# A change to a kernel

A Trainium2 kernel in raw Bass. Each change is traced through the code before it is run; then its result is given, and at the end why.

## The inputs

The reference program's inputs, by name, type and shape:

~~~text
x: float32 [16, 56, 128]
ctx_1024: float32 [16, 1500, 128]
mask_Bx1xSxS2_if1: int32 [16, 1, 56, 1500]
g_xattn: float32 [2]
g_ffn: float32 [2]
L0_xattn_Wv: float32 [8, 8]
L0_xattn_Wk: float32 [8, 8]
L0_xattn_Wq: float32 [8, 8]
L0_xattn_Wo: float32 [128, 128]
L0_xattn_bo: float32 [128]
L0_ffn_gate_w: float32 [128, 8]
L0_ffn_sh_gate: float32 [128, 256]
L0_ffn_sh_up: float32 [128, 256]
L0_ffn_sh_down: float32 [256, 128]
L0_ffn_rt_gate: float32 [8, 128, 256]
L0_ffn_rt_up: float32 [8, 128, 256]
L0_ffn_rt_down: float32 [8, 256, 128]
L1_xattn_Wq: float32 [1024, 128]
L1_xattn_bq: float32 [1024]
L1_xattn_Wkv: float32 [2048, 128]
L1_xattn_bkv: float32 [2048]
L1_xattn_Wo: float32 [128, 1024]
L1_xattn_bo: float32 [128]
L1_ffn_w_gate: float32 [512, 128]
L1_ffn_w_up: float32 [512, 128]
L1_ffn_w_down: float32 [128, 512]
~~~

## The kernel

This version passes the check below. Parts that the changes do not touch are left out, as marked.

~~~python
import concourse.bass as bass
from concourse import mybir
from contextlib import ExitStack
import math
import struct
F32 = mybir.dt.float32
F16 = mybir.dt.float16
BF16 = mybir.dt.bfloat16
I32 = mybir.dt.int32
ALU = mybir.AluOpType
ACT = mybir.ActivationFunctionType
AX = mybir.AxisListType
def wait(engine, semaphore, value):
    if not isinstance(value, int) or value > 0:
        engine.wait_ge(semaphore, value)
def flamingo_kernel(nc, x, ctx_in, mask, g_xattn, g_ffn,
                    wv0, wk0, wq0, wo0, bo0, gate_w, sh_gate, sh_up, sh_down, rt_gate, rt_up, rt_down,
                    wq1, bq1, wkv1, bkv1, wo1, bo1, w_gate, w_up, w_down, out):
    B, S, E = x.shape
    S2 = ctx_in.shape[1]
    H = 16
    D0 = E // H
    D1 = wq1.shape[0] // H
    KC = 12
    KP = S2 // KC
    ROWS = H * S
# ... lines 27 to 30 left out
    HG = H // G
# ... lines 32 to 35 left out
    NP = KC // 2
# ... lines 37 to 40 left out
    KS = 33 + 2 * D0
    HP = H // 2
    T1 = ROWS // 128
    UC = KC // 2
    NE = gate_w.shape[1]
    INNER0 = sh_gate.shape[1]
# ... lines 47 to 56 left out
    LAST = B // 2 - 1
    EARLY = (B - 2) * S // 128
    ctx = ExitStack()
    with ctx:
# ... lines 61 to 63 left out
        def sem(name):
            if name not in sems:
                sems[name] = ctx.enter_context(nc.semaphore(name))
            return sems[name]
        ident = sb("ident", [128, 128])
        ident16 = sb("ident16", [128, 128], F16)
        ones_f = sb("ones_f", [128, 128])
        half_neg = sb("half_neg", [128, TT])
        head_of = sb("head_of", [128, H])
        inverse_row = sb("inverse_row", [4, 128])
        row_of = sb("row_of", [RT, H // 2, S], BF16)
        negc = sb("negc", [RT, 4], F16)
        unfold = sb("unfold", [128, 4])
        none_valid = sb("none_valid", [RT, 1], F16)
        part_max = sb("part_max", [128, T0, 2])
        expert_id = sb("expert_id", [128, NE])
        expert_row = sb("expert_row", [NE, NE, 128], F16)
# ... lines 81 to 91 left out
        gate_w_sb = sb("gate_w_sb", [128, NE])
        g_w = sb("g_w", [128, NE + 1, INNER0])
        u_w = sb("u_w", [128, NE + 1, INNER0])
        warm = sb("warm", [128, 1])
        q_bias = sb("q_bias", [128, H])
# ... lines 97 to 101 left out
        one_hot_t = sb("one_hot_t", [NE, NTOK], F16)
# ... lines 103 to 118 left out
        c_in = [sb(f"c_in{p}", [KP, KC, E]) for p in range(2)]
# ... lines 120 to 129 left out
        at = [0]
        def carve(shape, dt=F32):
# ... lines 132 to 135 left out
            t = region[0:shape[0], at[0]:at[0] + words]
            at[0] += words
            assert at[0] <= REGION, at[0]
# ... lines 139 to 144 left out
        q0 = carve([64 + KS, B, HP // 2, 2, 64], F16)
        c_stack = [carve([64 + KS, HP // 2, KC, 128], F16) for _ in range(2)]
        scores_end = at[0]
# ... lines 148 to 151 left out
        assert at[0] <= B * ROWS
        u0 = carve([128, 2, 2, R0])
        out0_w = carve([128, 4, 128])
        c_sum = [carve([KP, 8, 32]) for _ in range(2)]
        any_row = [carve([KP, S]) for _ in range(2)]
        u_raw = [carve([128, R0]) for _ in range(2)]
# ... lines 158 to 160 left out
        split_at = B * ROWS + H * 128
        c_split0 = carve([128, KC, 2, G, 32], F16)
        c_t0 = carve([128, 2, KC, 128], F16)
        mask_flat = [carve([RT, S2 + 4], BF16) for _ in range(2)]
        mask_bias = [m[:, 0:S2].rearrange("q (c k) -> q c k", c=KC) for m in mask_flat]
        before_p0 = at[0]
        p0 = carve([KP, KC, HALF_ROWS])
        after_p0 = at[0]
        c_pv = [carve([KP, KC, 8, 32]) for _ in range(2)]
        sum_6 = carve([KP, 6, E])
        spread_w = carve([128, 4, 32])
        q_now = [carve([64 + KS, HP // 2, 2, 64], F16) for _ in range(2)]
        at[0] = before_p0
        a_heads = carve([128, HP, 2, 64])
        v_heads = carve([128, 4, 128])
        w8 = carve([128, 3, D0])
# ... lines 177 to 179 left out
        assert at[0] <= after_p0
        at[0] = 0
        wo1_t = carve([128, 8, 128])
        d_w = carve([128, NE + 1, IC, 128])
        g_split = carve([128, NE + 1, 2, INNER0], F16)
        u_split = carve([128, NE + 1, 2, INNER0], F16)
        d_split = carve([128, NE + 1, 2, IC, 128], F16)
        assert at[0] <= scores_end
        at[0] = 0
        q1 = carve([128, 2, B, ROWS], F16)
        out1_w = carve([128, H, 128])
        assert at[0] == split_at
        carve([128, KC, 2, E], F16)
        c_keep1 = [carve([128, KC, 2, E], F16)[0:KP],
                   g_w[:].rearrange("p e i -> p (e i)")[0:KP, 0:KC * E].bitcast(F16)
                   .rearrange("p (c n e) -> p c n e", c=KC, n=2)]
        c_t1 = [carve([128, 2, KC, 128], F16) for _ in range(2)]
        GROUPS1 = [(0, 4), (4, T1)]
        before_p1 = at[0]
        p1 = [carve([128, 2, KC, 128 * (b - a)], F16) for a, b in GROUPS1]
        u1 = carve([128, 2, ROWS])
        at[0] = before_p1
        a1_w = carve([128, H, 128])
        xs_split = carve([128, 2, NTOK], F16)
        xn_split = carve([128, 2, NTOK], F16)
        x_exp = [carve([128, 2, 512], F16) for _ in range(2)]
        hot_mask = [carve([128, 512], F16) for _ in range(2)]
        silu0 = carve([128, 2, 512])
        act0 = carve([128, 2, 512])
        act_split = [carve([128, 2, 512], F16) for _ in range(3)]
        g_flat, u_flat = (w[:].rearrange("p e i -> p (e i)") for w in (g_w, u_w))
# ... lines 211 to 213 left out
        halves1 = [t.bitcast(F16).rearrange("p (n c k) -> p n c k", n=2, c=KC)
                   for t in (u_flat[:, tern_words:tern_words + KC * 128], wg_sb[:].rearrange("p n j h -> p (n j h)"))]
        w_tern, w_tern_t = (t.bitcast(BF16).rearrange("p (n j h) -> p n j h", n=3, j=JC)
                            for t in (g_flat[:, words:words + words // 2], u_flat[:, 0:words // 2]))
        at[0] = 0
        xq = carve([128, TT, E], BF16)
        xq_t = carve([128, TT, 128], BF16)
        hq = carve([128, 2, INNER1], BF16)
        hq_t = carve([128, 2, JC, 128], BF16)
        silu1 = carve([128, 2, INNER1])
# ... lines 224 to 229 stand in the diff
        T_BANK = 6
        def score_banks1(par, t):
            first = 3 * ((t + par) % 2)
            return bank[:, first:first + 3, 0:4 * KP]
        def pair(u):
            return bank[:, 3 + 2 * (u % 2):5 + 2 * (u % 2), :]
        def pair_flat(u, dt=F32):
            t = pair(u).rearrange("p a b -> p (a b)")
            return t if dt is F32 else t.bitcast(dt)
# ... lines 239 to 247 stand in the diff
        def wait_ring0(pe, b, par, *what):
            k, at_b, at_par = RING0.index(what) - 2, b, par
            while True:
                if k < 0:
                    k, at_b, at_par = k + len(RING0), b - 1, 1 - par
                fixed = isinstance(at_b, int)
                if fixed and at_b < 0:
                    pe.wait_ge(sem(f"ct_done0_{k % 2}"), 2)
                    return
                kind, n = RING0[k][:2]
                if fixed and (kind == "spread" and at_b == 0 or kind == "prep" and at_b >= B - 2 or kind == "s" and at_b == B
                              or kind == "neg" and n == 1 and at_b == B - 1):
                    k -= 2
                    continue
                if kind == "s":
                    pe.wait_ge(sem("exp0"), at_b * (2 * NP) + (NP * n + RING0[k][2] + 1))
                elif kind == "prep":
                    pe.wait_ge(sem(f"ct_done0_{n}"), at_b + 3)
                elif kind == "spread":
                    pe.wait_ge(sem("inv0"), at_b * 2 + (n - 1))
                    if n == 0 and at_par == 1 and not (fixed and at_b < 3):
                        pe.wait_ge(sem("block_done0"), at_b - 1)
                else:
                    pe.wait_ge(sem("neg_row0"), at_b * 2 + (n + 2))
                    if n == 1:
                        pe.wait_ge(sem("any_row0"), at_b + 2)
                return
        def wait_apart(engine, name, *waits):
            for semaphore, count in waits:
                wait(engine, semaphore, count)
            engine.sem_inc(sem(f"passed_{name}"), 1)
        def batches(engine, body):
            body(0, 0, True, False)
            body(1, 1, False, False)
            with engine.Fori(1, LAST) as i:
                body(i * 2, 0, False, False)
                body(i * 2 + 1, 1, False, False)
            body(B - 2, 0, False, False)
            body(B - 1, 1, False, True)
        def per_use(b, par, n):
            if isinstance(b, int):
                return ((b - par) // 2 + 1) * n
            return (b - par) * (n // 2) + n
# ... lines 291 to 304 left out
        def load(engine, name, pairs):
            for dst, src in pairs:
                few = src.shape[-1] * src.shape[0] <= 1024 or len(src.shape) == 2 and src.shape[1] <= 8
                engine.dma_start(dst, src, allow_slow_non_contiguous=few).then_inc(sem(name), 16)
        def sync_load_context(sp, b, par):
            wait_apart(sp, "sp", (sem("low0"), b - 1))
            wait_apart(sp, "sp", (sem("c_sum0"), b - 1))
            sp.dma_start(c_in[par][:], ctx_in[b].rearrange("(p c) e -> p c e", c=KC)).then_inc(sem(f"ctx_in0_{par}"), 16)
        def sync_load_mask(sp, b):
# ... lines 314 to 329 stand in the diff
        def sync_split_out(sp, b):
            wait_apart(sp, "sp", (sem("low0"), b + 1))
            sp.dma_start(split_rows[b], c_split0[0:KP].rearrange("p c n g d -> p c n (g d)")).then_inc(sem("split_out0"), 16)
        def sync_turned_out(sp, b):
            wait_apart(sp, "sp", (sem("ct_done0_1"), b + 1))
            sp.dma_start(turned_rows[b], c_t0).then_inc(sem("turned_out0"), 16)
        def sync_turned_in(sp, b, par, n):
            if n == 0:
                wait_apart(sp, "sp", (sem("scores1"), (b - 1) * T1))
            sp.dma_start(c_t1[par][:, n], turned_rows[b, :, n]).then_inc(sem("turned_in1"), 16)
        def sync_keep(sp, b, par, third):
            if third == 0:
                wait_apart(sp, "sp", (sem("pv_done1"), 4 * (b - 1)))
            part = slice(4 * third, 4 * third + 4)
# ... lines 344 to 346 left out
        def sync_turn1(sp, b, par, t):
            grp = 0 if t < GROUPS1[1][0] else 1
            first = GROUPS1[grp][0]
            if t == first:
                wait_apart(sp, "sp", (sem("pv_done1"), 4 * (b - 1) + 2 * grp + 2))
            wait_apart(sp, "sp", (sem("low_done1"), b * T1 + t + 1))
            sp.dma_start_transpose(p1[grp][:, 1, :, 128 * (t - first):128 * (t - first + 1)],
# ... lines 354 to 357 left out
            wait_apart(sp, "sp", (sem("inverse_row1"), 2 * b + grp + 1))
# ... lines 359 to 362 left out
            wait_apart(sp, "sp", (sem("inverse_out1"), (2 * b + grp + 1) * 16))
            wait_apart(sp, "sp", (sem("u_scaled1"), 2 * b + grp))
# ... lines 365 to 368 left out
        def _(sp):
            load(sp, "in_x", [(x_tok[:], x.rearrange("b s e -> (b s) e").rearrange("(t p) e -> p t e", p=128))])
            for n, w in enumerate((wq0, wk0, wv0)):
                sp.dma_start(w8[:, n, :], w.unsqueeze(0).broadcast_to((H, D0, D0))).then_inc(sem("in_w8"), 16)
            load(sp, "in_w0", [(wo0_sb[:], wo0), (bo0_col[:], bo0.rearrange("(e o) -> e o", o=1))])
            sync_load_context(sp, 0, 0)
            sp.wait_ge(sem("mask_gap"), 1)
            sync_load_mask(sp, 0)
# ... lines 377 to 387 stand in the diff
                    kv = wkv1.rearrange("(k two part d) e -> two part d k e", two=2, part=2, d=D1)
# ... lines 389 to 408 stand in the diff
                bq = bq1.rearrange("(k two p) -> two p k", two=2, p=D1)
                bkv = bkv1.rearrange("(k two part d) -> two part d k", two=2, part=2, d=D1)
                sp.wait_ge(sem("const_0"), 10)
                load(sp, "in_w1", [(bq1_pad[0:64, :, 0], bq[0]), (bq1_pad[64:128, :, 1], bq[1]),
                                   (bo1_col[:], bo1.rearrange("(e o) -> e o", o=1))])
                for two in range(2):
                    load(sp, "in_bv", [(bv1_col[64 * two:64 * two + 64], bkv[two, 1])])
                load(sp, "in_wf", [(wg_sb[:, 0], w_gate.rearrange("(j p) h -> p j h", p=128)),
                                   (wg_sb[:, 1], w_up.rearrange("(j p) h -> p j h", p=128)),
# ... lines 418 to 428 stand in the diff
            load(sp, "in_down0", [
                (d_w[:, 0:NE].rearrange("p e c h -> p (e c) h"), rt_down.rearrange("e (c p) h -> p (e c) h", p=128)),
                (d_w[:, NE], sh_down.rearrange("(c p) h -> p c h", p=128))])
            sp.wait_ge(sem("projected0"), B)
            for n in range(2):
                sync_turned_in(sp, 0, 0, n)
            sp.wait_ge(sem("w_tern"), 3)
            for third in range(2):
                sync_keep(sp, 0, 0, third)
            def layer1(b, par, first, last):
                sync_keep(sp, b, par, 2)
                for t in range(T1):
                    sync_turn1(sp, b, par, t)
                    if t == 1 and not first:
                        sync_inverse_out1(sp, b - 1, 1 - par, 1)
                    if t == 2 and not first:
# ... lines 445 to 453 left out
            batches(sp, layer1)
# ... lines 455 to 467 left out
        def pool_high1(pool, b, par, t):
            wait_apart(pool, "pool", (sem("exp_done1"), b * T1 + t + 1), (sem("turned_high1"), 2 * (b * T1 + t - 1)))
            pool.tensor_copy(halves1[(t + par) % 2][:, 0, :, 0:KP], e_row[(t + par) % 2][:].rearrange("p (c k) -> p c k", c=KC))\
                .then_inc(sem("high_done1"), 1)
        @block.gpsimd
        def _(pool):
# ... lines 474 to 482 left out
            pool.affine_select(out=head_of[:], in_=head_of[:], compare_op=ALU.is_ge, fill=0.0, base=0,
                               pattern=[[-D0, H]], channel_multiplier=1).then_inc(sem("const"), 1)
            pool.affine_select(out=spread_w[:], in_=spread_w[:], compare_op=ALU.not_equal, fill=1.0, base=0,
                               pattern=[[-32, 4], [0, 32]], channel_multiplier=1).then_inc(sem("const"), 1)
            pool.affine_select(out=row_of[:], in_=row_of[:], compare_op=ALU.not_equal, fill=1.0, base=0,
                               pattern=[[0, H // 2], [-1, S]], channel_multiplier=1).then_inc(sem("const"), 1)
            pool.wait_ge(sem("const"), 6)
            pool.affine_select(out=head_of[:], in_=head_of[:], compare_op=ALU.is_ge, fill=0.0, base=D0 - 1,
                               pattern=[[D0, H]], channel_multiplier=-1).then_inc(sem("const"), 1)
            pool.affine_select(out=row_of[:], in_=row_of[:], compare_op=ALU.not_equal, fill=1.0, base=-64,
                               pattern=[[0, H // 2], [-1, S]], channel_multiplier=1).then_inc(sem("const"), 1)
# ... lines 494 to 506 left out
            for p in range(2):
                pool.memset(c_pv[p][:, :, :, 0:1], 1.0).then_inc(sem("pv_const"), 1)
                pool.memset(c_sum[p][:, :, 0:1], float(KC)).then_inc(sem("pv_const"), 1)
            def split0(b, par):
                wait_apart(pool, "pool", (sem(f"ctx_in0_{par}"), per_use(b, par, 16)), (sem("ct_turned0"), 2 * b),
                           (sem("split_out0"), 16 * b))
                source = c_in[par][:].rearrange("p c (g d) -> p c g d", g=G)
                high, low = c_split0[0:KP, :, 0], c_split0[0:KP, :, 1]
                pool.tensor_copy(high, source).then_inc(sem("high0"), 1)
                pool.wait_ge(sem("high0"), b + 1)
                pool.tensor_tensor(low, source, high, ALU.subtract).then_inc(sem("low0"), 1)
            def mask0(b, par):
                wait_apart(pool, "pool", (sem("mask_in"), (b + 1) * 32), (sem("part_max0"), 2 * T0 * (b - 1)),
                           (sem("st0"), (b - 1) * (2 * NP)))
                pool.tensor_scalar(mask_bias[par][:], mask_in.rearrange("q (p c) -> q c p", c=KC),
                                   0.0, NEG, ALU.is_equal, ALU.mult).then_inc(sem("mask_done"), 1)
            def context_pv0(b, par):
                wait_apart(pool, "pool", (sem(f"ctx_in0_{par}"), per_use(b, par, 16)), (sem("pv_done0"), 2 * (b - 1)),
# ... lines 525 to 535 left out
                                   sum_3[:, 2, :].rearrange("p (j d) -> p j d", d=16), ALU.add).then_inc(sem("c_sum0"), 1)
            def divide0(b, par, h):
                pool.wait_ge(sem("inv0"), b * 2 + (h + 1))
                if par == 0 and h == 0 and not (isinstance(b, int) and b < 2):
                    pool.wait_ge(sem("projected0"), b)
                pool.tensor_tensor(u0[:, par, h, :], u_raw[h][:], inv_b[:], ALU.mult).then_inc(sem("u_done0"), 1)
            split0(0, 0)
            mask0(0, 0)
            split0(1, 1)
# ... lines 545 to 554 stand in the diff
                    context_pv0(b + 1, 1 - par)
                    context_sum0(b + 1, 1 - par)
                if not first:
                    divide0(b - 1, 1 - par, 1)
                if isinstance(b, int) and b >= B - 2:
                    pool.wait_ge(sem("in_ffn0"), 16 * 5)
                    w = (g_w, u_w)[b - (B - 2)]
                    pool.tensor_scalar(w[:], w[:], W_SCALE, None, ALU.mult).then_inc(sem("gu_scaled"), 1)
            batches(pool, layer0)
            divide0(B - 1, 1, 0)
            divide0(B - 1, 1, 1)
            def low_weights(third):
                part = slice(3 * third, 3 * third + 3)
                for n, (w, split) in enumerate(((g_w, g_split), (u_w, u_split))):
# ... lines 569 to 591 left out
            def layer1(b, par, first, last):
                for t in range(T1):
                    pool_high1(pool, b, par, t)
            batches(pool, layer1)
# ... lines 596 to 603 left out
        def pe_block_turn(pe, ready, tiles, where, name="block_ready"):
            pe.wait_ge(sem(name), ready)
            for t in tiles:
                pe.transpose(where(t), block_t[:, 128 * t:128 * (t + 1)], ident[:]).then_inc(sem("block_turned"), 1)
        def pe_norm_half(pe, tiles):
            pe.wait_ge(sem("ln_norm"), TT * 2 + tiles[-1] + 1)
            for t in tiles:
                pe.transpose(in_bank_7(t), x_norm[:, t, :], ident[:]).then_inc(sem("ln_turned"), 1)
# ... lines 612 to 618 stand in the diff
                             c_stack[par][low:low + KS, t % 4, 4 * k:4 * k + 4, 0:KP], start=True, stop=True)
            if k != 0:
                last.then_inc(sem("scores0"), 1)
        def pe_neg0(pe, b, par, h, place):
            pe.wait_ge(sem("negc0"), b * 2 + (h + 1))
            for t in range(4):
                last = pe.matmul(place[:, 0, R0 * t:R0 * (t + 1)].rearrange("p (o s) -> p o s", o=2),
                                 negc[:, t:t + 1].broadcast_to((RT, 128)),
# ... lines 627 to 631 left out
        def pe_st0(pe, b, par, h, i, rows=None):
# ... lines 633 to 636 left out
            low = 64 * h
            into = ring0("s", h, i)
            def masks(n):
                c = 2 * i + n
                pe.matmul(into[:, n, 0:HALF_ROWS], mask_flat[par][low:low + S, KP * c:KP * c + 128],
                          row_of[low:low + S].rearrange("p h s -> p (h s)"), start=True, stop=False)
            def scores(n, pairs):
                for g in pairs:
                    last = pe.matmul(into[:, n, R0 * g:R0 * (g + 1)].rearrange("p (o s) -> p o s", o=2),
                                     c_stack[par][low:low + KS, g, 2 * i + n, :], q_now[par][low:low + KS, g, :, 0:S],
# ... lines 647 to 658 left out
            scores(1, range(4)).then_inc(sem("st0"), 1)
        def pe_pv0(pe, b, par, h, i):
            if i == 0:
                wait(pe, sem("u_raw0"), b * 2 + h)
                pe.wait_ge(sem("c_sum0"), b + 1)
                pe.wait_ge(sem("any_row0"), b + 1)
            pe.wait_ge(sem("exp0"), b * (2 * NP) + (NP * h + i + 1))
# ... lines 666 to 669 left out
            if i == NP - 1:
# ... lines 671 to 676 left out
            pe.wait_ge(sem("u_raw0"), b * 2 + (h + 1))
            pe.matmul(place[:, 0, 0:R0], spread_w[:].rearrange("p a b -> p (a b)"), u_raw[h][:], start=True, stop=True)\
                .then_inc(sem("spread0"), 1)
        def pe_proj0(pe, b, place):
            pe.wait_ge(sem("u_done0"), b * 2)
# ... lines 682 to 685 left out
        def pe_prep0(pe, b, n, place):
            pe.wait_ge(sem("low0"), b + 1)
            if isinstance(b, int) and b == 0 and n == 0:
                pe.wait_ge(sem("const"), 3)
            into = place.rearrange("p a b -> p (a b)").bitcast(F16)
            for c in range(KC):
                last = pe.transpose(into[:, 128 * c:128 * (c + 1)],
                                    c_split0[:, c, n].rearrange("p g d -> p (g d)"), ident16[:])
            last.then_inc(sem("ct_turned0"), 1)
        def projected1():
            return bank[:, T_BANK, 0:2 * S]
        def turned_half1():
            return bank[:, T_BANK, :].bitcast(F16)[:, 0:UC * 128]
        def pe_turn1(pe, b, par, t, u, after_proj=False):
# ... lines 700 to 704 left out
            if isinstance(b, int) and b == B - 1 and t in (3, 4) and u == 0:
# ... lines 706 to 710 left out
        def pe_proj1(pe, b):
            pe.wait_ge(sem("u_scaled1"), b * 2)
            for h in range(H):
                last = pe.matmul(projected1().rearrange("p (b s) -> p b s", b=2),
                                 out1_w[:, h, :], u1[:, :, S * h:S * (h + 1)], start=(h == 0), stop=(h == H - 1))
# ... lines 716 to 718 left out
        def pe_inverse1(pe, b, par, grp):
            a, z = GROUPS1[grp]
            pe.wait_ge(sem("inv_done1"), b * T1 + z)
            pe.wait_ge(sem("high_copied1"), 2 * (b * T1 + (T1 - 1 if grp == 1 and not (isinstance(b, int) and b == B - 1)
                                                            else T1 if grp == 1 else 3)))
            if grp == 0 and isinstance(b, int) and b == B - 1:
# ... lines 725 to 736 left out
        def pe_pv1(pe, b, par, grp, first, end):
            a, z = GROUPS1[grp]
            cols = 128 * (z - a)
            if first == 0:
# ... lines 741 to 744 left out
                if grp == 0:
                    pe.wait_ge(sem(f"kept1_{par}"), per_use(b, par, 48))
            for c in range(first, end):
                for cl, pl in ((0, 0), (0, 1), (1, 0)):
                    last = pe.matmul(bank[:, U_BANK, 0:cols], c_keep1[par][:, c, cl, :], p1[grp][0:KP, pl, c, :],
                                     start=(c == 0 and cl + pl == 0), stop=(c == KC - 1 and cl == 1))
                if c in (UC - 1, KC - 1):
                    last.then_inc(sem("pv_done1"), 1)
        @block.tensor
        def _(pe):
# ... lines 755 to 762 left out
            for n in range(2 * H):
                h, half = n // 2, n % 2
                if n >= 3:
                    pe.wait_ge(sem("q0_low"), n - 2)
                low = 64 * (h // 8)
                pe.matmul(bank[low:low + 64, n % 3, 0:HALF], a_heads[:, h // 2, h % 2],
# ... lines 769 to 777 left out
                if n == 12:
                    pe.wait_ge(sem("w0_sb"), 2)
                    for k in range(2):
                        pe_prep0(pe, 0, k, pair(k))
            pe.wait_ge(sem("q0_low"), 2 * H)
            pe.wait_ge(sem("const_set"), 3)
            pe.wait_ge(sem("stack_const"), 64)
# ... lines 785 to 790 left out
            pe_prep0(pe, 1, 0, pair(0))
            pe.wait_ge(sem("ct_done0_1"), 1)
            pe_prep0(pe, 1, 1, pair(1))
            def layer0(b, par, first, last):
                for h in range(2):
                    before = (b, par, 0) if h == 1 else (b - 1, 1 - par, 1)
                    after = (b, par, 1) if h == 0 else (b + 1, 1 - par, 0)
                    has_before, has_after = h == 1 or not first, h == 0 or not last
                    for i in range(NP):
                        if has_before and i >= 2:
                            pe_pv0(pe, *before, i)
                        rows = None
# ... lines 803 to 811 stand in the diff
                            if h == 0 and par == 1 and not (isinstance(b, int) and b < 3):
                                pe_proj0(pe, b - 1, ring0("spread", h))
                    pe_pv0(pe, b, par, h, 0)
                    if has_after:
                        wait_ring0(pe, b, par, "neg", h)
                        pe_neg0(pe, *after, ring0("neg", h))
                    pe_pv0(pe, b, par, h, 1)
            batches(pe, layer0)
            wait_ring0(pe, B, 0, "spread", 0)
            pe_spread0(pe, B - 1, 0, ring0("spread", 0))
            for i in range(2, NP):
                pe_pv0(pe, B - 1, 1, 1, i)
            pe.wait_ge(sem("exp0"), B * 2 * NP)
            pe_spread0(pe, B - 1, 1, ring0("spread", 1))
            pe_proj0(pe, B, ring0("spread", 1))
            pe_block_turn(pe, 1, range(TT), in_banks_56)
            pe.wait_ge(sem("in_w1"), 16 * 9)
            pe.wait_ge(sem("in_bv"), 16 * 2)
            for n in range(8):
                last = pe.transpose(bank[:, 3 + n // 4, 128 * (n % 4):128 * (n % 4 + 1)], wo1_sb[:, n, :], ident[:])
            last.then_inc(sem("w1_turned"), 1)
            def heads4(two, k, n, lhs, rhs, name):
                rows = slice(64 * two, 64 * two + 64)
                for j in range(4):
# ... lines 836 to 848 left out
            pe.wait_ge(sem("in_ffn0"), 16 * 5)
            pe.wait_ge(sem("ln_t"), 4)
            for t in range(TT):
                last = pe.matmul(bank[:, 2, NE * t:NE * (t + 1)], x_norm_t[:, 128 * t:128 * (t + 1)],
                                 gate_w_sb[:], start=True, stop=True)
# ... lines 854 to 891 left out
            for k in range(8):
                last = pe.matmul(bank[:, 7, H:H + 1], wo1_t[:, k, :], bv1_col[:, k:k + 1], start=(k == 0), stop=(k == 7))
            last.then_inc(sem("w1_bias"), 1)
            pe.wait_ge(sem("xs_t"), 4)
            for m in range(UNITS0):
# ... lines 897 to 909 left out
                for w, at in ((g_split, 0), (u_split, 1)):
                    for wl, xl in ((0, 0), (0, 1), (1, 0)):
                        moving = x_exp[(half * NE + e) % 2][:, xl, 0:z - a] if e < NE else xn_split[:, xl, a:z]
                        last = pe.matmul(bank[:, 1 + 2 * (m % 2) + at, 0:z - a], w[:, e, wl, 128 * ic:128 * (ic + 1)], moving,
# ... lines 914 to 934 left out
            for n in range(2 * H):
                h, half = n % H, n // H
# ... lines 937 to 941 left out
                if n == H:
# ... lines 943 to 948 left out
            pe.wait_ge(sem("q1_low"), 2 * H)
            pe_scores1(pe, 0, 0, 0)
            def layer1(b, par, first, last):
                for t in range(T1):
                    if t < T1 - 1:
                        pe_scores1(pe, b, par, t + 1)
                    elif not last:
                        pe_scores1(pe, b + 1, 1 - par, 0)
                    turn = (b, par, t - 1) if t > 0 else (b - 1, 1 - par, T1 - 1)
                    has_turn = not (first and t == 0)
                    proj = t == T1 - 1 and par == 0 and not first
                    if t >= 5:
                        product = (b, par, 0, 3 * (t - 5), 3 * (t - 4))
                    elif t < 2:
# ... lines 963 to 965 left out
                    has_product = t >= 5 or not first
                    middle = product[4] if t == 1 else product[3] + (3 if t in (0, 4) else 2)
                    if t == 0 and not first:
# ... lines 969 to 974 left out
                    if t == 4 or t == 0 and not first:
# ... lines 976 to 979 left out
                    elif has_turn:
# ... lines 981 to 992 left out
            batches(pe, layer1)
            pe_turn1(pe, B - 1, 1, T1 - 1, 0)
            pe_pv1(pe, B - 1, 1, 0, 6, KC)
            pe_turn1(pe, B - 1, 1, T1 - 1, 1)
            pe_inverse1(pe, B - 1, 1, 1)
            pe_pv1(pe, B - 1, 1, 1, 0, KC)
# ... lines 999 to 1042 left out
        def act_exp0(act, b, par, h, i):
            act.wait_ge(sem("st0"), b * (2 * NP) + (NP * h + i + 1))
            act.activation(p0[:, 2 * i:2 * i + 2, :], ring0("s", h, i)[0:KP, :, 0:HALF_ROWS], ACT.Exp, scale=SCALE0)\
                .then_inc(sem("exp0"), 1)
        def act_u0(act, b, par, h):
            act.wait_ge(sem("pv_done0"), b * 2 + (h + 1))
            if not (isinstance(b, int) and b == 0):
                act.wait_ge(sem("spread0"), b * 2 + (h - 1))
                act.wait_ge(sem("u_done0"), b * 2 + (h - 1))
            act.copy(u_raw[h][:], bank[:, U_BANK, 0:R0]).then_inc(sem("u_raw0"), 1)
# ... lines 1053 to 1066 left out
        def act_high1(act, b, par, t, u):
            grp = 0 if t < GROUPS1[1][0] else 1
            at = t - GROUPS1[grp][0]
            act.wait_ge(sem("turned_high1"), 2 * (b * T1 + t) + u + 1)
            if at == 0:
                wait(act, sem("pv_done1"), 4 * (b - 1) + 2 * grp + u + 1)
            act.copy(p1[grp][:, 0, UC * u:UC * (u + 1), 128 * at:128 * (at + 1)],
# ... lines 1074 to 1079 left out
        def act_context0(act, b, par, n, place):
            act.wait_ge(sem("ct_turned0"), 2 * b + n + 1)
            if not (isinstance(b, int) and b == 0):
                act.wait_ge(sem("turned_out0"), 16 * b)
            act.copy(c_t0[:, n].rearrange("p c k -> p (c k)"),
                     place.rearrange("p a b -> p (a b)").bitcast(F16)[:, 0:KC * 128]).then_inc(sem(f"ct_done0_{n}"), 1)
        @block.scalar
        def _(act):
            def load_table(function):
                act.activation(warm[:], ones_f[:, 0:1], function).then_inc(sem("warm"), 1)
            load(act, "in_gates", [(gates[:, 0:2], g_xattn.rearrange("(o n) -> o n", o=1).broadcast_to((128, 2))),
# ... lines 1091 to 1097 left out
            for n in range(2 * H):
                h, half = n // 2, n % 2
                act.wait_ge(sem("q0_made"), n + 1)
                low, g = 64 * (h // 8), h % 8 // 2
                act.copy(q0[low:low + KS, 8 * half:8 * half + 8, g, h % 2, 0:S],
                         bank[low:low + KS, n % 3, 0:HALF].rearrange("p (b s) -> p b s", s=S)).then_inc(sem("q0_high"), 1)
                if n == 10:
                    act.wait_ge(sem("w0_made"), 3)
                    act.copy(out0_w[:].rearrange("p a e -> p (a e)"), bank[:, 4, :]).then_inc(sem("w0_sb"), 1)
            load_table(ACT.Exp)
            def layer0(b, par, first, last):
                for h in range(2):
                    for i in range(NP):
# ... lines 1111 to 1118 stand in the diff
                act_context0(act, 1, 1, n, pair(n))
            batches(act, layer0)
            act_u0(act, B - 1, 1, 1)
            def gu_high(third):
                part = slice(3 * third, 3 * third + 3)
                for w, split in ((g_w, g_split), (u_w, u_split)):
                    act.copy(split[:, part, 0, :], w[:, part, :]).then_inc(sem("gu_high"), 1)
            act.wait_ge(sem("gu_scaled"), 2)
            act.wait_ge(sem("st0"), B * 2 * NP)
            gu_high(0)
            gu_high(1)
            act_block0(act, B, ring0("spread", 1))
# ... lines 1131 to 1151 left out
            for third in range(3):
                part = slice(3 * third, 3 * third + 3)
# ... lines 1154 to 1191 left out
            act.activation(q_bias[:], bank[:, 7, 0:H], ACT.Copy, scale=SCALE1).then_inc(sem("bias1"), 1)
            act.activation(bias1[:], bank[:, 7, H:H + 1], ACT.Identity, bias=bo1_col[:]).then_inc(sem("bias1"), 1)
# ... lines 1194 to 1213 left out
            for n in range(2 * H):
                h, half = n % H, n // H
                if n == H:
# ... lines 1217 to 1224 left out
            def layer1(b, par, first, last):
                for t in range(T1):
                    if t == 0 and not first:
# ... lines 1228 to 1231 left out
                    has_turn = not (first and t == 0)
                    proj = t == T1 - 1 and par == 0 and not first
                    if proj:
                        act_block1(act, b)
                    elif has_turn:
# ... lines 1237 to 1239 left out
                    elif not last:
# ... lines 1241 to 1246 left out
            batches(act, layer1)
# ... lines 1248 to 1287 left out
        def dve_residual(dve, turned, gate, tiles, where):
            dve.wait_ge(sem("block_turned"), turned)
# ... lines 1290 to 1302 left out
        def dve_neg0(dve, b, par, h, place):
            dve.wait_ge(sem("part_max0"), 2 * (b * T0 + (4 * h + 4)))
            tiles = slice(4 * h, 4 * h + 4)
# ... lines 1306 to 1313 left out
            row = slice(64 * h + 32, 64 * h + 33)
# ... lines 1315 to 1319 left out
        def dve_inv0(dve, b, h, place):
            dve.wait_ge(sem("spread0"), b * 2 + (h + 1))
            if not (isinstance(b, int) and b == 0 and h == 0):
                dve.wait_ge(sem("u_done0"), b * 2 + h)
            dve.reciprocal(inv_b[:], place[:, 0, 0:R0]).then_inc(sem("inv0"), 1)
        def dve_context(dve, halves):
            for n in halves:
                dve.wait_ge(sem("ct_turned0"), n + 1)
                dve.tensor_copy(c_t0[:, n].rearrange("p c k -> p (c k)"),
                                pair_flat(n, F16)[:, 0:KC * 128]).then_inc(sem(f"ct_done0_{n}"), 1)
# ... lines 1330 to 1348 left out
        def dve_low1(dve, b, par, t):
            dve.wait_ge(sem("high_done1"), b * T1 + t + 1)
            if not (isinstance(b, int) and b == 0 and t < 2):
# ... lines 1352 to 1354 left out
            dve.tensor_tensor(half[:, 1, :, 0:KP], e_row[(t + par) % 2][:].rearrange("p (c k) -> p c k", c=KC),
                              half[:, 0, :, 0:KP], ALU.subtract).then_inc(sem("low_done1"), 1)
        @block.vector
        def _(dve):
            fold_twice = struct.unpack("<f", struct.pack("<I", 0x54005400))[0]
            dve.memset(block_t[0:1, 0:KC * 64], fold_twice).then_inc(sem("const_set"), 1)
# ... lines 1361 to 1368 left out
            for n in range(3):
                dve.tensor_tensor(block_diag[:, n, :].rearrange("p (h d) -> p h d", d=D0),
                                  w8[:, n, :].unsqueeze(1).broadcast_to((128, H, D0)),
                                  head_of[:].unsqueeze(2).broadcast_to((128, H, D0)), ALU.mult).then_inc(sem("diag"), 1)
# ... lines 1373 to 1376 left out
            for at in (0, 2 * D0, 33):
                for o in range(2):
                    dve.tensor_copy(a_heads[:, :, o, at + D0 * o:at + D0 * (o + 1)],
                                    bank[:, 2, 0:E].rearrange("p (g o d) -> p g o d", o=2, d=D0)[:, :, o, :])\
                        .then_inc(sem("w0_place"), 1)
            for n in range(4):
                a, odd = n // 2, n % 2
                dve.tensor_copy(v_heads[:, n, :].rearrange("p (j r) -> p j r", r=32)[:, :, 1 + D0 * odd:1 + D0 * (odd + 1)],
                                block_diag[:, 2, :].rearrange("p (a j o d) -> p a j o d", a=2, j=4, o=2)[:, a, :, odd, :])\
                    .then_inc(sem("w0_place"), 1)
            for n in range(2 * H):
                h, half = n // 2, n % 2
                dve.wait_ge(sem("q0_high"), n + 1)
                at, g = 64 * (h // 8), h % 8 // 2
                low = q0[at + 32:at + KS, 8 * half:8 * half + 8, g, h % 2, 0:S]
                dve.tensor_tensor(low, bank[at + 32:at + KS, n % 3, 0:HALF].rearrange("p (b s) -> p b s", s=S), low,
                                  ALU.subtract).then_inc(sem("q0_low"), 1)
# ... lines 1394 to 1399 left out
            def layer0(b, par, first, last):
                for h in range(2):
                    after = (b, par, 1) if h == 0 else (b + 1, 1 - par, 0)
                    has_after = h == 0 or not last
                    for t in range(4):
                        if has_after:
                            dve_max0(dve, after[0], after[1], 4 * after[2] + t)
                        if t == 1 and not first:
                            dve_inv0(dve, b - 1, h, ring0("spread", h))
                    if has_after:
                        dve_neg0(dve, *after, ring0("neg", h))
            batches(dve, layer0)
            for h in range(2):
                dve_inv0(dve, B - 1, h, ring0("spread", h))
# ... lines 1414 to 1444 left out
            for third in range(3):
                part = slice(3 * third, 3 * third + 3)
# ... lines 1447 to 1460 left out
            def ternary(step):
# ... lines 1462 to 1467 left out
                elif step == 3:
# ... lines 1469 to 1475 left out
                else:
# ... lines 1477 to 1480 left out
                    elif step % 3 == 2:
# ... lines 1482 to 1505 left out
            for n in range(2 * H):
                h, half = n % H, n // H
                dve.wait_ge(sem("q1_high"), n + 1)
                part = (slice(None), slice(8 * half, 8 * half + 8), slice(S * h, S * (h + 1)))
# ... lines 1510 to 1522 left out
            def layer1(b, par, first, last):
                for t in range(T1):
                    nxt = (b, par, t + 1) if t < T1 - 1 else (b + 1, 1 - par, 0)
                    if t in (2, 5) and not first:
# ... lines 1527 to 1539 left out
            batches(dve, layer1)
# ... lines 1541 to 1603 left out
def build(nc, arrays_of):
    args = [nc.dram_tensor(f"in_{n}", a.shape, mybir.dt.from_np(a.dtype), kind="ExternalInput").ap()
            for n, a in arrays_of.items()]
    out = nc.dram_tensor("out_x", arrays_of['x'].shape, F32, kind="ExternalOutput").ap()
# ... lines 1608 to 1617 left out
~~~

## The check

Each version is built for the chip and then run in the instruction-level simulator with its race detector on. The run must end, and the outputs must be finite and agree with the reference within bounds. A version can fail by a data race, a semaphore race, a deadlock, NaN or inf, wrong values, a read of memory that it has not written, or a refusal by the build. The simulator fills memory that was never written with NaN and refuses most reads of bytes that still belong to an earlier tile.

## Change 1, to the kernel above

~~~diff
--- before.py
+++ after.py
@@ -224,6 +224,7 @@
         act1 = carve([128, 2, INNER1])
         split_rows = nc.dram_tensor("split_rows", [B, KP, KC, 2, E], F16, kind="Internal").ap()
         turned_rows = nc.dram_tensor("turned_rows", [B, 128, 2, KC, 128], F16, kind="Internal").ap()
+        stack_rows = nc.dram_tensor("stack_rows", [2, 2, KS, HP // 2, KC * 128], F16, kind="Internal").ap()
         inverse_rows = nc.dram_tensor("inverse_rows", [2, ROWS], F32, kind="Internal").ap()
         bank = ctx.enter_context(nc.psum_tensor("bank", [128, 8, 512], F32))
         U_BANK = 7
@@ -239,9 +240,10 @@
         def pair_chunks(u, cols):
             return pair_flat(u)[0:KP, 0:UC * 128].rearrange("p (c n) -> p c n", n=128)[:, :, 0:cols]
         block = ctx.enter_context(nc.Block())
-        RING0 = [("s", 0, 0), ("s", 0, 1), ("spread", 0), ("s", 0, 2), ("s", 0, 3), ("s", 0, 4), ("s", 0, 5), ("neg", 0),
-                 ("s", 1, 0), ("s", 1, 1), ("prep", 0), ("spread", 1), ("s", 1, 2), ("s", 1, 3), ("prep", 1),
-                 ("s", 1, 4), ("s", 1, 5), ("neg", 1)]
+        RING0 = [("s", 0, 0), ("s", 0, 1), ("spread", 0), ("s", 0, 2), ("s", 0, 3), ("prep", 0), ("s", 0, 4), ("s", 0, 5),
+                 ("neg", 0), ("s", 1, 0), ("prep", 1), ("s", 1, 1), ("spread", 1), ("s", 1, 2), ("s", 1, 3), ("s", 1, 4),
+                 ("s", 1, 5), ("neg", 1)]
+        PREP_AT = {(0, 3): 0, (1, 0): 1}
         ROWS_AT = (0, 1, 3, 4)
         def ring0(*what):
             return pair(RING0.index(what))
@@ -314,16 +316,28 @@
             wait_apart(sp, "sp", (sem("mask_done"), b))
             for at in (0, 64):
                 sp.dma_start(mask_in[at:at + S], mask[b, 0]).then_inc(sem("mask_in"), 16)
-        def sync_stack(sp, b, par):
-            wait_apart(sp, "sp", (sem("st0"), (b - 1) * (2 * NP)))
+        def sync_image(sp, b, par):
             wait_apart(sp, "sp", (sem("turned_out0"), 16 * (b + 1)))
+            if not (isinstance(b, int) and b < 2):
+                for half in range(2):
+                    wait_apart(sp, "sp", (sem(f"stack{par}_{half}"), per_use(b - 2, par, 32)))
             turned = turned_rows[b].rearrange("(g p) n c k -> p n g (c k)", p=2 * D0)
             for half in range(2):
                 for at, n in ((0, 0), (2 * D0, 1), (33, 0)):
-                    sp.dma_start(c_stack[par][64 * half + at:64 * half + at + 2 * D0].rearrange("p g c k -> p g (c k)"),
-                                 turned[:, n, 4 * half:4 * half + 4]).then_inc(sem(f"stack{par}_{half}"), 16)
-                if isinstance(b, int) and b == 0:
-                    sp.wait_ge(sem("q0_low"), 2 * H)
+                    sp.dma_start(stack_rows[par, half, at:at + 2 * D0], turned[:, n, 4 * half:4 * half + 4])\
+                        .then_inc(sem("image0"), 16)
+        def sync_stack(sp, b, par):
+            wait_apart(sp, "sp", (sem("st0"), (b - 1) * (2 * NP)))
+            wait_apart(sp, "sp", (sem("image0"), 96 * (b + 1)))
+            if isinstance(b, int) and b == 0:
+                sp.wait_ge(sem("stack_const"), 64)
+            for half in range(2):
+                low = slice(64 * half, 64 * half + KS)
+                sp.dma_start(c_stack[par][low].rearrange("p g c k -> p (g c k)"),
+                             stack_rows[par, half].rearrange("p g x -> p (g x)")).then_inc(sem(f"stack{par}_{half}"), 16)
+            if isinstance(b, int) and b == 0:
+                sp.wait_ge(sem("q0_low"), 2 * H)
+            for half in range(2):
                 low = slice(64 * half, 64 * half + KS)
                 sp.dma_start(q_now[par][low].rearrange("p g o s -> p (g o s)"),
                              q0[low, b].rearrange("p g o s -> p (g o s)")).then_inc(sem(f"stack{par}_{half}"), 16)
@@ -377,11 +391,28 @@
             sync_load_context(sp, 1, 1)
             sp.wait_ge(sem("const_set"), 1)
             for p in range(2):
-                for at in (32, 96):
-                    sp.dma_start(c_stack[p][at:at + 1].rearrange("p g c k -> p g (c k)"),
+                for half in range(2):
+                    sp.dma_start(stack_rows[p, half, 32:33],
                                  block_t[0:1, 0:KC * 64].bitcast(F16).unsqueeze(1).broadcast_to((1, HP // 2, KC * 128)))\
                         .then_inc(sem("stack_const"), 16)
             def layer0(b, par, first, last):
+                ahead = B - b if isinstance(b, int) else B
+                if ahead > 1:
+                    sync_stack(sp, b + 1, 1 - par)
+                if ahead > 2:
+                    sync_split_out(sp, b + 2)
+                    sync_load_mask(sp, b + 2)
+                    sync_turned_out(sp, b + 2)
+                    sync_image(sp, b + 2, par)
+                if ahead > 3:
+                    sync_load_context(sp, b + 3, 1 - par)
+                if first:
+                    load(sp, "in_ffn0", [(gate_w_sb[:], gate_w)])
+                    load_ffn0(g_w, rt_gate, sh_gate)
+                if ahead == B - 1:
+                    load_ffn0(u_w, rt_up, sh_up)
+                if ahead == 2:
+                    load_small()
                 if last:
                     load(sp, "in_w1", [(wo1_sb[:], wo1.rearrange("e (k p) -> e k p", p=128)),
                                        (wq1_sb[:], wq1.rearrange("(k p) e -> p k e", p=128))])
@@ -389,20 +420,6 @@
                     for two in range(2):
                         load(sp, "in_w1", [(wk1_sb[64 * two:64 * two + 64], kv[two, 0]),
                                            (wv1_sb[64 * two:64 * two + 64], kv[two, 1])])
-                else:
-                    sync_stack(sp, b + 1, 1 - par)
-                    if not (isinstance(b, int) and b + 2 >= B):
-                        sync_load_context(sp, b + 2, par)
-                        sync_load_mask(sp, b + 2)
-                        sync_split_out(sp, b + 2)
-                        sync_turned_out(sp, b + 2)
-                    if first:
-                        load(sp, "in_ffn0", [(gate_w_sb[:], gate_w)])
-                        load_ffn0(g_w, rt_gate, sh_gate)
-                    elif isinstance(b, int) and b == 1:
-                        load_ffn0(u_w, rt_up, sh_up)
-                    elif isinstance(b, int):
-                        load_small()
             def load_ffn0(w, routed, shared):
                 load(sp, "in_ffn0", [(w[:, 0:NE, :], routed.rearrange("e h i -> h e i")), (w[:, NE, :], shared)])
             def load_small():
@@ -418,11 +435,20 @@
                                    (wg_sb[:, 2], w_down.rearrange("h (j p) -> h j p", p=128))])
             sync_split_out(sp, 0)
             sync_turned_out(sp, 0)
-            sync_stack(sp, 0, 0)
             sync_load_mask(sp, 1)
             sync_split_out(sp, 1)
+            sync_image(sp, 0, 0)
+            sync_stack(sp, 0, 0)
+            sync_load_context(sp, 2, 0)
             sync_turned_out(sp, 1)
-            batches(sp, layer0)
+            sync_image(sp, 1, 1)
+            layer0(0, 0, True, False)
+            layer0(1, 1, False, False)
+            with sp.Fori(1, LAST - 1) as i:
+                layer0(i * 2, 0, False, False)
+                layer0(i * 2 + 1, 1, False, False)
+            for b in range(B - 4, B):
+                layer0(b, b % 2, False, b == B - 1)
             sp.wait_ge(sem("split_out0"), 16 * B)
             sp.wait_ge(sem("turned_out0"), 16 * B)
             sp.wait_ge(sem("st0"), B * 2 * NP)
@@ -545,10 +571,10 @@
             context_pv0(0, 0)
             context_sum0(0, 0)
             def layer0(b, par, first, last):
+                if not (isinstance(b, int) and b + 2 >= B):
+                    split0(b + 2, par)
                 if not last:
                     mask0(b + 1, 1 - par)
-                if not (isinstance(b, int) and b + 2 >= B):
-                    split0(b + 2, par)
                 if not first:
                     divide0(b - 1, 1 - par, 0)
                 if not last:
@@ -612,7 +638,7 @@
         def pe_rows0(pe, b, par, t, k):
             low = 64 * (t // 4)
             if t % 4 == 0 and k == 0:
-                pe.wait_ge(sem(f"stack{par}_{t // 4}"), per_use(b, par, 64))
+                pe.wait_ge(sem(f"stack{par}_{t // 4}"), per_use(b, par, 32))
             if k != 1:
                 wait(pe, sem("part_max0"), 2 * (b * T0 + t - 1) + (1 if k == 0 else 2))
             last = pe.matmul(bank[:, k, 0:4 * KP], q_now[par][low:low + KS, t % 4].rearrange("p o s -> p (o s)"),
@@ -803,9 +829,10 @@
                         if i in ROWS_AT and has_after:
                             rows = (after[0], after[1], 4 * after[2] + ROWS_AT.index(i))
                         pe_st0(pe, b, par, h, i, rows)
-                        if i in (1, 3) and h == 1 and not (isinstance(b, int) and b + 2 >= B):
-                            wait_ring0(pe, b, par, "prep", i // 2)
-                            pe_prep0(pe, b + 2, i // 2, ring0("prep", i // 2))
+                        if (h, i) in PREP_AT and not (isinstance(b, int) and b + 2 >= B):
+                            n = PREP_AT[h, i]
+                            wait_ring0(pe, b, par, "prep", n)
+                            pe_prep0(pe, b + 2, n, ring0("prep", n))
                         if i == 1 and not first:
                             wait_ring0(pe, b, par, "spread", h)
                             pe_spread0(pe, b - 1, h, ring0("spread", h))
@@ -1111,8 +1138,9 @@
                         if i == NP - 1 and (h == 1 or not first):
                             act_u0(act, *((b, par, 0) if h == 1 else (b - 1, 1 - par, 1)))
                         act_exp0(act, b, par, h, i)
-                        if h == 1 and i in (1, 3) and not (isinstance(b, int) and b + 2 >= B):
-                            act_context0(act, b + 2, par, i // 2, ring0("prep", i // 2))
+                        if (h, i) in PREP_AT and not (isinstance(b, int) and b + 2 >= B):
+                            n = PREP_AT[h, i]
+                            act_context0(act, b + 2, par, n, ring0("prep", n))
                         if h == 0 and i == 1 and par == 1 and not (isinstance(b, int) and b < 3):
                             act_block0(act, b - 1, ring0("spread", 0))
             for n in range(2):
~~~

### Trace

1. The hunks in order.
- Hunk 1: adds the DRAM tensor `stack_rows` [2, 2, KS, HP//2, KC*128] F16.
- Hunk 2: reorders `RING0`, which selects PSUM pairs (banks 3-4 or 5-6) by index parity; adds `PREP_AT`.
- Hunk 3: splits the old `sync_stack` into `sync_image` (DRAM to DRAM, new semaphore `image0`) and `sync_stack` (one DMA per half into `c_stack`, one into `q_now`).
- Hunk 4: sends the constant row to `stack_rows` and reorders the sync layer, with `ahead` guards.
- Hunk 5: new sync prologue and explicit batch loop.
- Hunk 6: Pool runs `split0(b + 2)` before `mask0(b + 1)`.
- Hunk 7: PE waits for 32 per use instead of 64.
- Hunks 8 and 9: PE and ACT place prep at (h, i) = (0, 3) and (1, 0).

2. Shapes and initialisation of `stack_rows`. With E = 128 and H = 16, D0 = 8 and KS = 49. The image writes rows 0-15, 16-31 and 33-48; the constant DMA writes row 32 for both p and both halves. All 49 rows are written. Source `turned[:, n, 4*half:4*half+4]` is [16, 4, 1536], equal to the destination. The read flattens to [49, 6144] on both sides. The first stack waits `stack_const` 64, all four constant DMAs, and `image0` 96. Nothing unwritten is read.

3. Are the counts right? Each image has six DMAs, 96. `sync_stack(b)` waits `96 * (b + 1)`. Image 1 is issued after stack 0's wait, and image b+2 after stack b+1's wait, so the wait always demands the full total issued. `stack{par}_{half}` receives 16 from `c_stack` and 16 from `q_now`, 32 per use; PE asks 32. Image 4 (at b = 2) waits `per_use(2, 0, 32)` = 64, and in the loop form (2-0)*16+32 = 64: stacks 0 and 2 landed. Image reuse of `stack_rows[par]` is ordered.

4. Reuse of `c_stack`: stack b waits `st0` (b-1)*12, all scores of batch b-2 finished. The old writer of that buffer was awaited by PE on the same chain. Closed.

5. Does the sync loop cover each batch? Batches 0, 1, then i = 1..LAST-2 gives 2..B-5, then B-4..B-1. In the register loop `ahead = B`, and the largest b+3 is B-2. For integer b, b+3 is issued while `ahead > 3`. Context 2 is in the prologue, so contexts 3..B-1 come from b = 0..B-4. `load_small` runs at B-2, and `u_w` at b = 1. Complete.

6. Could the new order deadlock? Prologue: split_out 1 waits `low0` 2, which needs Pool's `split0(1)`, which needs `ct_turned0` 2 (PE at n == 12) and `split_out0` 16. Neither needs stack 0. Context 2 waits `c_sum0` 1, from Pool's prologue. Turned_out 1 needs PE prep 1, which follows stack 0. A middle trip b: stack b+1 waits `st0` 12b; split_out b+2 waits Pool's split, which needs context b+2 and split_out b+1, both from sync layer b-1. Turned_out b+2 needs ACT at (1, 0), whose PE rows need stack b+1, already issued. Context b+3 needs `c_sum0` b+2, made in Pool's layer b from `pv_done0` 2b. No cycle appears in the printed lines.

7. Does load_context b+3 overwrite live data? It waits `low0` b+2 and `c_sum0` b+2, covering the readers of batch b+1 in the same `c_in`. ACT's `c_t0` write for b+2 waits `turned_out0` 16*(b+2), so turned_out b+1 has finished. Closed.

8. Ring in the loops. New indices: s00 0, s01 1, spread0 2, s02 3, s03 4, prep0 5, s04 6, s05 7, neg0 8, s10 9, prep1 10, s11 11, spread1 12, s12 13, s13 14, s14 15, s15 16, neg1 17. PE issues in this order: prep0 after s(0,3), prep1 after s(1,0), spread after i = 1. For b = 0, s13 at 14 looks at 12, spread, skipped, then 10, prep1, waiting `ct_done0_1` 3. For B-2, s05 looks at 5, skipped, then 3. Pair reuse inside `wait_ring0` holds. `pe_st0`'s own call is in left-out lines.

9. What of ring uses outside `wait_ring0`? The PE tail is:
`wait_ring0(pe, B, 0, "spread", 0)`, `pe_spread0(pe, B - 1, 0, ring0("spread", 0))`, four pv steps, `pe.wait_ge(sem("exp0"), B * 2 * NP)`, `pe_spread0(pe, B - 1, 1, ring0("spread", 1))`.
Before the change, spread0 had index 2 (pair 0) and spread1 index 11 (pair 1). Pair 1's last user was s14, which the `exp0` wait covers. Now spread1 has index 12, so pair 0, bank 3, columns 0:R0: the very place of the spread0 result.

10. Who reads the first result? `dve_inv0(B-1, 0)` waits `spread0` 2(B-1)+1, then `dve.reciprocal(inv_b[:], place[:, 0, 0:R0])` and increments `inv0`. Does the second PE write wait for it? `exp0` counts ACT exponentials only. `pe_spread0` h = 1 waits `u_raw0` 2B. That comes from `act_u0(B-1, 1, 1)`, which waits `pv_done0` 2B, `spread0` 2(B-1) and `u_done0` 2(B-1). The last counts divides through batch B-2, not divide (B-1, 0). `pe_pv0` for h = 1 waits `u_raw0` 2(B-1)+1, `c_sum0`, `any_row0` and `exp0`. None follows `inv0` 2(B-1)+1.

11. Could another edge order them? `pe_proj0(B)` waits `u_done0` 2B, but it stands after the second spread. The left-out lines 671 to 676 near the pv end are unseen. The printed chain leaves the DVE read of bank 3 and the PE write of bank 3 unordered. The Trainium skill's PSUM page asks for semaphore guarding per bank and quadrant; a TensorE write against a VectorE read there is a collision. The four pv steps usually give DVE enough time, so values would probably stay right, but a race detector needs an edge.

12. Weighing: DRAM staging, counts and queue order close. The one open fault is the tail, where both spreads share pair 0 and `inv0` is not awaited. It exists on every run as an unordered pair, so the forecast is a data race on PSUM bank 3 between DVE's reciprocal for (B-1, 0) and PE's spread for (B-1, 1).

Verdict before the run: it fails with a data race (chance of passing: 10 in 100).

### Result

The version failed with a data race.

~~~text
PsumBankConflict: PSUM bank conflict (core 0): PE WRITE(bank) and the earlier DVE READ(bank) both use PSUM bank 3, partitions 0-31, and nothing orders them: the earlier instruction is DVE instruction #745 and engine PE is only synchronized with DVE instructions through #744.
Prior Instruction I-8879 : DVE Reciprocal wait:S[u_done0]>=30 out=[dt.float32@region_set+16144:[[35072, 128], [1, 112]]] in=[dt.float32@bank_set+1536:[[4096, 128], [1, 112]]]  update:S[inv0]++1
Current Instruction I-3961 :  PE Matmult wait:S[u_raw0]>=32 out=[dt.float32@bank_set+1536:[[4096, 128], [1, 112]]] in=[dt.float32@region_set+16032:[[35072, 128], [1, 112]], dt.float32@region_set+33632:[[35072, 128], [1, 128]]] start_tensor_calc=True stop_tensor_calc=True tile_size=(128, 128) tile_position=(0, 0)  update:S[spread0]++1
~~~

## Trying a fix

Steps 9 to 11 found it. `wait:S[u_done0]>=30` gives B = 16: the prior DVE Reciprocal is (B-1, 0), and the PE Matmult with `u_raw0` 32 is spread (B-1, 1). Both use bank 3. PE needs `inv0` 2B-1 = 31 before that spread.

~~~diff
--- before.py
+++ after.py
@@ -850,4 +850,5 @@
                 pe_pv0(pe, B - 1, 1, 1, i)
             pe.wait_ge(sem("exp0"), B * 2 * NP)
+            pe.wait_ge(sem("inv0"), 2 * B - 1)
             pe_spread0(pe, B - 1, 1, ring0("spread", 1))
             pe_proj0(pe, B, ring0("spread", 1))
~~~

Count 31 arrives with exactly the reciprocal in the message. It needs `spread0` 31, already issued by PE, and `u_done0` 30 from batch B-2, so no cycle arises. `pe_proj0` waits `u_done0` 32, which follows the second reciprocal through Pool. The residual risk is a left-out use of banks 3 and 4 after the projection moved there; `block_ready` likely orders ACT's read before the later weight transposes. Chance of passing: 85 in 100.

The patched version passed the check.

The run confirms that the wait closes the race and brings no deadlock in the simulator; the patched version was not run on a chip. It cures the fault at its place. The wait stands once, in the tail: it holds the second spread, and the PE work queued behind it, until the first reciprocal is done. All of change 1 stays. The forecast's "likely" about `block_ready` rests on left-out lines; the pass agrees with it but does not show that edge.

## Why change 1 failed

The deciding rule, from the Trainium skill's page "PSUM — Partial Sum Buffer", is that TensorE writes and VectorE reads of one bank and quadrant must be ordered. Before the change the odd index 11 protected the tail: the first result lay in the other pair, and the `exp0` wait covered pair 1's last user, s14. That page has overlap raise an error and spoil data, so a chip is exposed; whether the two overlap in time was not run.

The trace in hindsight. Steps 9 and 10 decided it, and both hold.

Step 1 is false in its numbering. "Hunk 5: new sync prologue and explicit batch loop" is the sixth hunk, Pool's is the seventh, the 32 count is the eighth, and "Hunks 8 and 9: PE and ACT" are the ninth and tenth.

Step 11 left lines 671 to 676 open; the message settles that they give no edge. Its words that the four pv steps "usually give DVE enough time" were a guess. The patched version passes with one wait added, which supports the closings of steps 2 to 8 in the simulator.

To carry over. When a ring order that selects PSUM banks by index parity is changed, recompute the bank of every use outside the ring's own wait helper, the tail included, and name the wait, or the chain of waits, that orders that use after the last access to the bank and quadrant by another engine.
